# A change to a kernel

A Trainium2 kernel in raw Bass. Each change is traced through the code before it is run; then its result is given, and at the end why.

## The inputs

From the reference program:

~~~python
kernel_name = 'mk_xattn_seq_d4_seqx_r4_62b66b'
~~~

The reference program's inputs, by name, type and shape:

~~~text
x: float32 [4, 512, 256]
ctx_768: float32 [4, 64, 192]
L0_xattn_pre_w1: float32 [192, 256]
L0_xattn_pre_w2: float32 [256, 256]
L0_xattn_norm_w: float32 [4, 256]
L0_xattn_in_proj_w: float32 [4, 1024, 256]
L0_xattn_conv_w: float32 [4, 512, 4]
L0_xattn_conv_b: float32 [4, 512]
L0_xattn_x_proj_w: float32 [4, 48, 512]
L0_xattn_dt_proj_w: float32 [4, 512, 16]
L0_xattn_dt_proj_b: float32 [4, 512]
L0_xattn_A_log: float32 [4, 512, 16]
L0_xattn_D_param: float32 [4, 512]
L0_xattn_out_proj_w: float32 [4, 256, 512]
L0_xattn_final_norm_w: float32 [256]
L1_xattn_ln1_w: float32 [256]
L1_xattn_ln1_b: float32 [256]
L1_xattn_ln2_w: float32 [256]
L1_xattn_ln2_b: float32 [256]
L1_xattn_ln3_w: float32 [256]
L1_xattn_ln3_b: float32 [256]
L1_xattn_sa_qw: float32 [256, 256]
L1_xattn_sa_qb: float32 [256]
L1_xattn_sa_kw: float32 [256, 256]
L1_xattn_sa_kb: float32 [256]
L1_xattn_sa_vw: float32 [256, 256]
L1_xattn_sa_vb: float32 [256]
L1_xattn_sa_pw: float32 [256, 256]
L1_xattn_sa_pb: float32 [256]
L1_xattn_ca_qw: float32 [256, 256]
L1_xattn_ca_qb: float32 [256]
L1_xattn_ca_kw: float32 [256, 192]
L1_xattn_ca_kb: float32 [256]
L1_xattn_ca_vw: float32 [256, 192]
L1_xattn_ca_vb: float32 [256]
L1_xattn_ca_pw: float32 [256, 256]
L1_xattn_ca_pb: float32 [256]
L1_xattn_fc1_w: float32 [1024, 256]
L1_xattn_fc1_b: float32 [1024]
L1_xattn_fc2_w: float32 [256, 1024]
L1_xattn_fc2_b: float32 [256]
L2_xattn_wq1: float32 [256, 1024]
L2_xattn_wk1: float32 [256, 1024]
L2_xattn_wv1: float32 [256, 1024]
L2_xattn_wo1: float32 [1024, 256]
L2_xattn_g1: float32 [256]
L2_xattn_b1: float32 [256]
L2_xattn_wq2: float32 [256, 1024]
L2_xattn_wk2: float32 [192, 1024]
L2_xattn_wv2: float32 [192, 1024]
L2_xattn_wo2: float32 [1024, 256]
L2_xattn_g2: float32 [256]
L2_xattn_b2: float32 [256]
L2_xattn_w_ff: float32 [256, 2048]
L2_xattn_b_ff: float32 [2048]
L2_xattn_w_out: float32 [1024, 256]
L2_xattn_b_out: float32 [256]
L2_xattn_g3: float32 [256]
L2_xattn_b3: float32 [256]
L3_xattn_ln1_g: float32 [256]
L3_xattn_ln1_b: float32 [256]
L3_xattn_ln2_g: float32 [256]
L3_xattn_ln2_b: float32 [256]
L3_xattn_ln3_g: float32 [256]
L3_xattn_ln3_b: float32 [256]
L3_xattn_sa_wq: float32 [256, 1024]
L3_xattn_sa_wk: float32 [256, 1024]
L3_xattn_sa_wv: float32 [256, 1024]
L3_xattn_sa_wo: float32 [1024, 256]
L3_xattn_sa_bo: float32 [256]
L3_xattn_ca_wq: float32 [256, 1024]
L3_xattn_ca_wk: float32 [192, 1024]
L3_xattn_ca_wv: float32 [192, 1024]
L3_xattn_ca_wo: float32 [1024, 256]
L3_xattn_ca_bo: float32 [256]
L3_xattn_ff_w1: float32 [256, 2048]
L3_xattn_ff_b1: float32 [2048]
L3_xattn_ff_w2: float32 [1024, 256]
L3_xattn_ff_b2: float32 [256]
~~~

## The kernel

This version passes the check below. Parts that the changes do not touch are left out, as marked.

~~~python
import numpy as np
import concourse.bass as bass
from concourse import mybir
from contextlib import ExitStack
F32 = mybir.dt.float32
BF16 = mybir.dt.bfloat16
ALU = mybir.AluOpType
ACT = mybir.ActivationFunctionType
AX = mybir.AxisListType
P = 128
D = 256
KD = D // P
NB = 4
CTX = 192
EPS = 1e-5
START = 1
NPRE = 64
S0 = 512
T = NPRE + S0
HT = T // 2
NL = 4
NU = NL * NB
DI = 2 * D
KI = DI // P
DS = 16
# ... lines 26 to 34 left out
A_NORM = A_DTO + DI
A_CONV = A_NORM + KD
A_CB = A_CONV + KI * DC
A_DTB = A_CB + KI
A_LOG = A_DTB + KI
A_COLS = A_LOG + KI * DS
B_OUT = 0
# ... lines 42 to 64 stand in the diff
        def sb(name, shape, d=F32):
            return ctx.enter_context(nc.sbuf_tensor(name, shape, d))
        def sem(name):
            return ctx.enter_context(nc.semaphore(name))
        steps = []
        def step(name):
            steps.append(sem(name))
            return steps[-1]
        WA = sb("WA", [P, A_COLS])
        WB = sb("WB", [P, B_COLS])
# ... lines 75 to 79 left out
        HN = sb("HN", [P, KD, T])
        RSTD = sb("RSTD", [P, T])
        XPAD = sb("XPAD", [P, KI, PAD + T])
        E = XPAD[:, :, 0:T]
        LG = sb("LG", [P, KI, T])
        XS = sb("XS", [P, 2 * KI * T])
        ZS = sb("ZS", [P, 2 * KI * T])
        DT = sb("DT", [P, 2 * KI * T])
        DTX = sb("DTX", [P, 2 * KI * T])
        NEGA = sb("NEGA", [P, 2 * KI * DS])
        ALOG = sb("ALOG", [P, KI * DS])
        STK = sb("STK", [NBC, 2 * T], BF16)
        BCF = sb("BCF", [NXP, T])
# ... lines 93 to 101 stand in the diff
        s_h = sem("s_h")
        s_wa = sem("s_wa")
        s_wb = sem("s_wb")
        s_zero = step("s_zero")
        s_pmm = step("s_pmm")
        s_pact = step("s_pact")
        s_full = step("s_full")
        s_free = step("s_free")
        s_sq = step("s_sq")
        s_rstd = step("s_rstd")
        s_hn = step("s_hn")
# ... lines 113 to 116 left out
        s_bcf = step("s_bcf")
        s_stk = step("s_stk")
        s_sp = step("s_sp")
        s_dt = step("s_dt")
        s_bcs = step("s_bcs")
        s_da = step("s_da")
        s_u = step("s_u")
# ... lines 124 to 145 stand in the diff
                for s in steps:
                    sp.sem_inc(s, START)
        with nc.Block() as block:
            @block.sync
            def _(sp):
                sp.dma_start(ONES[:, :], ones).then_inc(s_const, 16)
                sp.dma_start(SELB[:, :], sel).then_inc(s_const, 16)
                sp.dma_start(FIN[:, :], fin_norm).then_inc(s_const, 16)
                sp.dma_start(hT[:, :, :].rearrange("p k (b t) -> p k b t", t=T)[:, 0, :, NPRE:T],
                             x_t[:, 0, :, :]).then_inc(s_h, 16)
                sp.dma_start(hT[:, :, :].rearrange("p k (b t) -> p k b t", t=T)[:, 1, :, NPRE:T],
# ... lines 157 to 173 stand in the diff
                pe.wait_ge(s_h, 64)
                ctx_in = XS[:, 0:2 * NB * NPRE].rearrange("p (k n) -> p k n", k=2)
                w1 = ZS[:, 0:2 * D].rearrange("p (k m) -> p k m", k=2)
                w2 = ZS[:, 2 * D:4 * D].rearrange("p (k m) -> p k m", k=2)
                for m in range(KD):
                    pe.matmul(Y[:, 512 * m:512 * m + 256], w1[:, 0, m * P:(m + 1) * P], ctx_in[:, 0, :],
                              start=True, stop=False)
# ... lines 181 to 183 left out
                mid = LG[:, 0:2, 0:256]
                for m in range(KD):
                    for k in range(KD):
                        mm = pe.matmul(Y[:, 1024 + 512 * m:1024 + 512 * m + 256], w2[:, k, m * P:(m + 1) * P],
                                       mid[:, k, :], start=(k == 0), stop=(k == KD - 1))
                    mm.then_inc(s_pmm, 1)
                w_in = WA[:, A_IN:A_XP].rearrange("p (k m) -> p k m", k=KD)
# ... lines 191 to 205 stand in the diff
                        for a in range(2):
                            mm = pe.matmul(PAIR[0:out_rows, a, 0:HT], lhs, rhs(a), start=start, stop=stop)
                        return mm
                    def cut(ap):
                        return lambda a: ap[:, a * HT:(a + 1) * HT]
                    def stack_half(p):
                        return lambda a: STK[:, bass.ds(p * T + a * HT, HT)]
                    def prep_step(kind, i):
                        use(kind, i)
                        if kind == "ms":
                            pe.wait_ge(s_sq, START + nxt + 1)
                            for k in range(KD):
                                mm = halves(P, ONES[:, :], cut(HN[:, k, :]), k == 0, k == KD - 1)
                        if kind == "xz":
                            if i == 0:
                                pe.wait_ge(s_wa, 16 * nxt + 16)
                                pe.wait_ge(s_hn, START + nxt + 1)
                            for k in range(KD):
                                mm = halves(P, w_in[:, k, i * P:(i + 1) * P], cut(HN[:, k, :]), k == 0, k == KD - 1)
                        if kind == "xp":
                            pe.wait_ge(s_xs, START + nxt + 1)
# ... lines 227 to 230 left out
                        if kind == "dt":
                            if i == 0:
                                pe.wait_ge(s_bcf, START + nxt + 1)
                            mm = halves(P, w_dto[:, i * P:(i + 1) * P], cut(BCF[NBC:NXP, :]), True, True)
                        mm.then_inc(s_full, 1)
                    def broadcast(s):
                        for j, kind in enumerate(("B", "C")):
                            use(kind, s)
                            if s == 0 and j == 0:
# ... lines 240 to 275 stand in the diff
                    mm.then_inc(s_full, 1)
            @block.scalar
            def _(act):
                links = [0]
                act.preload_act_table_set("silu_and_others")
                for m in range(KD):
                    act.wait_ge(s_pmm, START + m + 1)
                    act.activation(LG[:, m, 0:256], Y[:, 512 * m:512 * m + 256], ACT.Silu).then_inc(s_pact, 1)
                hv = hT[:, :, :].rearrange("p k (b t) -> p k b t", t=T)
                act.wait_ge(s_pmm, START + 2 * KD)
                for m in range(KD):
                    act.activation(hv[:, m, :, 0:NPRE],
# ... lines 288 to 297 stand in the diff
                    k0 = 9
                    step = [0]
                    def own(ins, wait=True):
                        step[0] += 1
                        ins.then_inc(s_ac, 1)
                        if wait:
                            act.wait_ge(s_ac, START + nxt * k0 + step[0])
# ... lines 305 to 313 stand in the diff
                    def prep_read(kind, i):
                        full(kind, i)
                        if kind == "ms":
                            own(act.activation(half(RSTD[:, :]), pair, ACT.Ln, bias=EPSC[:, 0:1]))
                            act.sem_inc(s_free, 1)
                            act.activation(RSTD[:, :], RSTD[:, :], ACT.Exp, scale=-0.5).then_inc(s_rstd, 1)
                        if kind == "xz" and i < KI:
                            act.activation(half(XPAD[:, i, PAD:PAD + T]), pair, ACT.Copy).then_inc(s_xi, 1)
# ... lines 322 to 328 stand in the diff
                            act.sem_inc(s_free, 1)
                        if kind == "xp":
                            act.activation(half(BCF[:, :]), PAIR[0:NXP, :, 0:HT], ACT.Copy).then_inc(s_bcf, 1)
                            act.wait_ge(s_bcf, START + nxt + 1)
                            act.sem_inc(s_free, 1)
                        if kind == "dt":
                            if i == 0:
                                act.wait_ge(s_conv, START + nxt * KI + KI)
                            bias = WA[:, A_DTB + i:A_DTB + i + 1]
                            act.activation(half(DT[:, bass.ds(off + i * T, T)]), pair, ACT.Relu, bias=bias)
                            own(act.activation(E[:, i, :].rearrange("p (a n) -> p a n", a=2), pair, ACT.Abs, bias=bias))
# ... lines 340 to 345 stand in the diff
                    def silus():
                        act.preload_act_table_set("silu_and_others")
                        act.wait_ge(s_conv, START + (nxt + 1) * KI)
                        own(act.activation(XS[:, bass.ds(off, KI * T)], XS[:, bass.ds(off, KI * T)], ACT.Silu), wait=False)
# ... lines 350 to 388 stand in the diff
                            silus()
                        if prep:
# ... lines 391 to 398 stand in the diff
                for b in range(NB):
                    act.wait_ge(s_tail, START + NU)
# ... lines 401 to 437 stand in the diff
                        ins.then_inc(s_dv, 1)
                        dve.wait_ge(s_dv, START + start + step[0])
                    def norm():
                        dve.wait_ge(s_rstd, START + nxt + 1)
                        dve.wait_ge(s_wa, 16 * nxt + 16)
                        for k in range(KD):
                            ins = dve.scalar_tensor_tensor(out=HN[:, k, :], in0=hT[:, k, bass.ds(hb, T)],
                                                           scalar=WA[:, A_NORM + k:A_NORM + k + 1],
                                                           in1=RSTD[:, :], op0=ALU.mult, op1=ALU.mult)
                        ins.then_inc(s_hn, 1)
                    def conv(c):
                        if c == 0:
                            own(dve.memset(XPAD[:, :, 0:PAD], 0.0))
                        dve.wait_ge(s_xi, START + nxt * KI + c + 1)
                        dst = XS[:, bass.ds(off + c * T, T)]
                        w = WA[:, A_CONV + c * DC:A_CONV + (c + 1) * DC]
                        own(dve.tensor_scalar(dst, XPAD[:, c, 0:T], w[:, 0:1], WA[:, A_CB + c:A_CB + c + 1], ALU.mult, ALU.add))
                        for j in range(1, DC):
                            ins = dve.scalar_tensor_tensor(out=dst, in0=XPAD[:, c, j:j + T], scalar=w[:, j:j + 1],
                                                           in1=dst, op0=ALU.mult, op1=ALU.add)
                            if j < DC - 1:
                                own(ins)
                        ins.then_inc(s_conv, 1)
                    def split_bc():
                        dve.wait_ge(s_bcf, START + nxt + 1)
                        stk = lambda r: STK[r * 32:(r + 1) * 32, bass.ds(npar * T, T)]
                        bc = BCF[0:NBC, :]
                        own(dve.tensor_copy(BCH[:, :], bc))
                        own(dve.tensor_tensor(bc, bc, BCH[:, :], ALU.subtract))
                        own(dve.tensor_copy(stk(0), BCH[0:32, :]))
                        own(dve.tensor_copy(BCH[:, :], bc))
                        own(dve.tensor_tensor(bc, bc, BCH[:, :], ALU.subtract))
                        own(dve.tensor_copy(stk(1), BCH[32:64, :]))
                        own(dve.tensor_copy(stk(2), BCF[64:96, :]))
                        dve.sem_inc(s_stk, 1)
                    def softplus():
                        dve.wait_ge(s_sp, START + nxt + 1)
                        dt = DT[:, bass.ds(off, KI * T)].rearrange("p (c t) -> p c t", c=KI)
                        for k in range(0, KI, KD):
                            e, ln, part = E[:, k:k + KD, :], LG[:, k:k + KD, :], HN[:, :, :]
                            own(dve.tensor_scalar(part, e, -0.5, 1.0, ALU.mult, ALU.add))
                            own(dve.tensor_tensor(part, part, e, ALU.mult))
                            own(dve.scalar_tensor_tensor(out=part, in0=e, scalar=EDGE, in1=part, op0=ALU.is_lt, op1=ALU.mult))
                            own(dve.scalar_tensor_tensor(out=ln, in0=e, scalar=EDGE, in1=ln, op0=ALU.is_ge, op1=ALU.mult))
                            own(dve.tensor_tensor(dt[:, k:k + KD, :], dt[:, k:k + KD, :], part, ALU.add))
                        own(dve.tensor_tensor(dt, dt, LG[:, :, :], ALU.add))
# ... lines 484 to 538 stand in the diff
                    for k in range(KD):
                        ins = dve.scalar_tensor_tensor(out=hT[:, k, b * T + NPRE:(b + 1) * T], in0=hT[:, k, b * T + NPRE:(b + 1) * T],
                                                       scalar=FIN[:, k:k + 1], in1=RSTD[:, 0:S0], op0=ALU.mult, op1=ALU.mult)
                    ins.then_inc(s_fin, 1)
CTX_C = CTX
NT = 3
NH = 16
HD = 64
HP = NH // 2
SC = 64
# ... lines 549 to 565 left out
def transformer_layers(nc, hT, IDENT, vecs, whp, wo, wff, ctx_t, ones, out):
    ctx = ExitStack()
    with ctx:
        def sb(name, shape, d=F32):
            return ctx.enter_context(nc.sbuf_tensor(name, shape, d))
        def sem(name):
            return ctx.enter_context(nc.semaphore(name))
        steps = []
        def step(name):
            steps.append(sem(name))
            return steps[-1]
        ONES = sb("ONES2", [P, P])
        EPSC = sb("EPSC2", [P, 1])
        VEC = sb("VEC", [P, V_COLS])
# ... lines 580 to 583 left out
        HN = sb("HN2", [P, KD, NB * S0])
# ... lines 585 to 591 left out
        KB = sb("KB", [P, NB, P])
        VB = sb("VB", [P, NB, P])
# ... lines 594 to 598 left out
        PS = ctx.enter_context(nc.psum_tensor("PS", [P, 8, 512], F32))
# ... lines 600 to 617 left out
        s_hn = step("t_normed")
# ... lines 619 to 655 left out
        with nc.Block() as block:
            @block.sync
            def _(sp):
                for s in steps:
                    sp.sem_inc(s, START)
        with nc.Block() as block:
            @block.sync
            def _(sp):
                sp.dma_start(ONES[:, :], ones).then_inc(s_const, 16)
                sp.dma_start(CTX[:, :, :], ctx_t.rearrange("p (k n) -> p k n", k=KD)).then_inc(s_const, 16)
                def pair(l, cross, h2, sub, first):
                    if not first:
                        sp.wait_ge(s_whpu, START + l * 2 * HP + cross * HP + h2 * 2 + sub - 1)
# ... lines 669 to 671 left out
                def layer(l, first):
                    if not first:
                        sp.wait_ge(s_x, START + l * XADD)
                    sp.dma_start(VEC[:, :], vecs[bass.ds(l, 1), :, :].rearrange("o p c -> (o p) c")).then_inc(s_vec, 16)
                    if first:
                        pair(0, 0, 0, 0, True)
                        pair(0, 0, 0, 1, True)
                    sp.dma_start(WFF[:, :], wff[bass.ds(l, 1), :, :].rearrange("o p c -> (o p) c")).then_inc(s_wff, 16)
                    with sp.Fori(1 if first else 0, 2 * HP // 2) as h2:
                        for sub in range(2):
                            pair(l, 0, h2, sub, False)
# ... lines 683 to 685 left out
                sp.wait_ge(s_x, START + NT * XADD)
                sp.dma_start(out[:, 0, :, :], xv[:, 0, :, :]).then_inc(s_out, 16)
                sp.dma_start(out[:, 1, :, :], xv[:, 1, :, :]).then_inc(s_out, 16)
                sp.wait_ge(s_out, 32)
            @block.gpsimd
            def _(pool):
# ... lines 692 to 694 left out
                def load_wo(n):
                    pool.dma_start(WO[:, :], wo[bass.ds(n, 1), :, :].rearrange("o p c -> (o p) c")).then_inc(s_wo, 16)
# ... lines 697 to 704 left out
            def _(pe):
# ... lines 706 to 717 left out
                def self_body(l, h2, sub, b):
                    it = l * HP * NB + h2 * 2 * NB + sub * NB + b
                    w = wq[sub]
                    for j in range(3):
                        if j == 0:
                            pe.wait_ge(s_hn, START + (3 * l + 1) * NB)
# ... lines 724 to 772 left out
                def cross_pair(l, h2, sub):
                    it = l * HP + h2 * 2 + sub
                    w = wq[sub]
                    pe.wait_ge(s_hn, START + (3 * l + 2) * NB)
# ... lines 777 to 831 left out
                def project(l, cross):
                    pe.wait_ge(s_wo, 16 * (2 * l + cross + 1))
                    if cross:
                        pe.wait_ge(s_ca, START + (l + 1) * HP * NB)
                    else:
                        pe.wait_ge(s_at, START + (l + 1) * HP * NB)
                    for b in range(NB):
                        for m in range(KD):
                            for h in range(HP):
                                mm = pe.matmul(PS[:, 2 * b + m, :], wo_s[:, h, m * P:(m + 1) * P],
                                               ATT[:, (h * NB + b) * S0:(h * NB + b + 1) * S0], start=(h == 0), stop=(h == HP - 1))
                            mm.then_inc(s_op, 1)
                def feed_forward(l):
                    with pe.Fori(0, NB) as b:
                        it = l * NB + b
                        def first(f):
                            if f == 0:
                                pe.wait_ge(s_wff, 16 * l + 16)
                                pe.wait_ge(s_hn, START + (3 * l + 3) * NB)
# ... lines 851 to 887 left out
            def _(act):
                act.wait_ge(s_zero, START + 3)
                def norm_all(l, w):
# ... lines 891 to 894 left out
                    for b in range(NB):
# ... lines 896 to 898 left out
                        act.activation(LRS[:, b, :], LRS[:, b, :], ACT.Exp, scale=-0.5).then_inc(s_rstd, 1)
# ... lines 900 to 914 left out
                def cross_pair(l, h2, sub):
# ... lines 916 to 918 left out
                    for j in range(2):
                        r = slice(j * HD, (j + 1) * HD)
                        ins = act.activation(KB[r, :, r], PS[r, 7, 0:NB * SC].rearrange("p (b m) -> p b m", b=NB), ACT.Identity,
                                             bias=VEC[r, bass.ds(V_BK + HP + hp, 1)])
                    ins.then_inc(s_ck, 1)
                    for j in range(2):
                        r, c = slice(j * HD, (j + 1) * HD), slice(j * HD, (j + 1) * HD)
                        ins = act.activation(VB[r, :, c], PS[r, 6, :].rearrange("p (b m) -> p b m", b=NB)[:, :, c], ACT.Copy)
# ... lines 927 to 968 left out
            def _(dve):
# ... lines 970 to 972 left out
                def norm_all(l, w):
# ... lines 974 to 977 left out
                    for b in range(NB):
                        dve.wait_ge(s_mean, START + n + b + 1)
                        for k in range(KD):
                            ins = dve.tensor_tensor(HN[:, k, b * S0:(b + 1) * S0], xv[:, k, b, :], PS[:, b, :], ALU.subtract)
                        ins.then_inc(s_cent, 1)
                    step = 0
                    for b in range(NB):
# ... lines 985 to 991 left out
                        for k in range(KD):
# ... lines 993 to 995 left out
                            ins = dve.tensor_scalar(v, v, VEC[:, c:c + 1], None, ALU.add)
# ... lines 997 to 1024 left out
                def cross_pair(l, h2, sub):
# ... lines 1026 to 1029 left out
                    def own(ins):
                        step[0] += 1
                        ins.then_inc(s_dv, 1)
                        dve.wait_ge(s_dv, START + start + step[0])
# ... lines 1034 to 1065 left out
                def add(l, w):
                    for b in range(NB):
                        for m in range(KD):
                            dve.wait_ge(s_op, START + (2 * l + w) * NB * KD + b * KD + m + 1)
                            c = V_BO + w * KD + m
                            dve.scalar_tensor_tensor(out=xv[:, m, b, :], in0=PS[:, 2 * b + m, :], scalar=VEC[:, c:c + 1],
                                                     in1=xv[:, m, b, :], op0=ALU.add, op1=ALU.add).then_inc(s_x, 1)
# ... lines 1073 to 1102 left out
def build(nc, a, out):
    ctx = ExitStack()
    with ctx:
        hT = ctx.enter_context(nc.sbuf_tensor("stream", [P, KD, NB * T], F32))
        IDENT = ctx.enter_context(nc.sbuf_tensor("ident_sb", [P, P], F32))
        s_id = ctx.enter_context(nc.semaphore("s_ident"))
        with nc.Block() as block:
            @block.sync
            def _(sp):
# ... lines 1112 to 1124 left out
def _mamba_arrays(w):
    wa, wb = [], []
# ... lines 1127 to 1134 left out
def _layer_arrays(kw):
# ... lines 1136 to 1138 left out
    layers.append(dict(
# ... lines 1140 to 1145 left out
        scale=(D // NH) ** -0.5))
    h = lambda n: kw["L2_xattn_" + n]
    layers.append(dict(
# ... lines 1149 to 1151 left out
        scale=HD ** -0.5))
# ... lines 1153 to 1168 left out
def kernel(**inputs):
# ... lines 1170 to 1173 left out
    wa, wb = _mamba_arrays(w)
# ... lines 1175 to 1198 left out
~~~

## The check

Each version is built for the chip and then run in the instruction-level simulator with its race detector on. The run must end, and the outputs must be finite and agree with the reference within bounds. A version can fail by a data race, a semaphore race, a deadlock, NaN or inf, wrong values, a read of memory that it has not written, or a refusal by the build. The simulator fills memory that was never written with NaN and refuses most reads of bytes that still belong to an earlier tile.

## Change 1, to the kernel above

~~~diff
--- before.py
+++ after.py
@@ -42,23 +42,36 @@
 B_D = B_OUT + KI * D
 B_COLS = B_D + KI
 NXZ = 2 * KI
-def window_uses(scan, prep):
-    uses = []
-    for s in range(-1, DS):
-        if scan and s + 1 < DS:
-            uses += [("B", s + 1), ("C", s + 1)]
-        if prep and s >= 0:
-            uses += [u for at, u in PREP_SLOTS if at == s]
-    if scan:
-        uses += [("O", m) for m in range(KD)]
-    return uses
+HK = KI // 2
+HC = HK * T
+NJ = 2 * DS
+NDA = 4
+NUH = 6
+SLOT = [j % 6 for j in range(12)] + [j % 5 for j in range(NJ - 12)]
+BEFORE = [max(i for i in range(-NJ, j) if SLOT[i % NJ] == SLOT[j]) for j in range(NJ)]
+YSEG = [(0, 512), (512, 1024), (1024, HC)]
+YHALF = 1536
 PREP_SLOTS = ([(0, ("ms", 0))] + [(1 + m, ("xz", m)) for m in range(NXZ)]
               + [(11, ("xp", 0))] + [(12, ("dt", c)) for c in range(2)]
               + [(13, ("dt", c)) for c in range(2, KI)])
-PREP_USES = window_uses(False, True)
-BOTH_USES = window_uses(True, True)
-SCAN_USES = window_uses(True, False)
-YSEG = [(a, min(a + 512, KI * T)) for a in range(0, KI * T, 512)]
+END_SLOTS = [(2, ("O", 0)), (4, ("O", 1))]
+def window_uses(scan, prep, end):
+    uses = [("B", 0), ("C", 0)] if scan else []
+    for s in range(DS):
+        if scan and s + 1 < DS:
+            uses += [("B", s + 1), ("C", s + 1)]
+        if prep:
+            uses += [u for at, u in PREP_SLOTS if at == s]
+        if end:
+            uses += [u for at, u in END_SLOTS if at == s]
+    return uses
+N_PREP = len(PREP_SLOTS)
+N_END = len(END_SLOTS)
+N_SCAN = 2 * DS
+def before(n, prep, scan, end):
+    if isinstance(n, int):
+        return prep * min(n + 1, NU) + scan * min(max(n, 0), NU) + end * max(n - 1, 0)
+    return prep * (n + 1) + scan * n + end * (n - 1)
 def mamba_stack(nc, hT, IDENT, wa, wb, x_t, ctx_t, pre_w, sel, ones, fin_norm):
     ctx = ExitStack()
     with ctx:
@@ -93,9 +106,9 @@
         BCH = sb("BCH", [NBC, T], BF16)
         BB = sb("BB", [P, 2, T])
         CB = sb("CB", [P, 2, T])
-        DA = sb("DA", [P, 2, KI * T])
-        UH = sb("UH", [P, 3, KI * T])
-        Y = ctx.enter_context(nc.psum_tensor("Y", [P, 5 * 512], F32))
+        DA = sb("DA", [P, NDA, HC])
+        UH = sb("UH", [P, NUH, HC])
+        Y = ctx.enter_context(nc.psum_tensor("Y", [P, 2 * YHALF], F32))
         PAIR = ctx.enter_context(nc.psum_tensor("PAIR", [P, 2, 512], F32))
         pair = PAIR[:, :, 0:HT]
         s_const = sem("s_const")
@@ -124,22 +137,24 @@
         s_scan = step("s_scan")
         s_hc = step("s_hc")
         s_y = step("s_y")
+        s_gate = step("s_gate")
+        s_add = step("s_add")
+        s_oc = step("s_oc")
         s_yv = step("s_yv")
         s_tail = step("s_tail")
         s_dv = step("s_dv")
         s_ac = step("s_ac")
         s_fin = step("s_fin")
+        ALL = NU * (N_PREP + N_SCAN + N_END)
         def half(ap):
             return ap.rearrange("p (a n) -> p a n", a=2)
-        def uses_of(scan, prep):
-            return BOTH_USES if scan and prep else SCAN_USES if scan else PREP_USES
-        def base_of(n, scan):
-            return 0 if not scan else len(PREP_USES) + n * len(BOTH_USES)
         def windows(eng, body):
-            body(0, False, True)
-            with eng.Fori(0, NU - 1) as n:
-                body(n, True, True)
-            body(NU - 1, True, False)
+            body(-1, False, True, False)
+            body(0, True, True, False)
+            with eng.Fori(1, NU - 1) as n:
+                body(n, True, True, True)
+            body(NU - 1, True, False, True)
+            body(NU, False, False, True)
         with nc.Block() as block:
             @block.sync
             def _(sp):
@@ -157,17 +172,23 @@
                              x_t[:, 1, :, :]).then_inc(s_h, 16)
                 sp.dma_start(XS[:, 0:2 * NB * NPRE], ctx_t).then_inc(s_h, 16)
                 sp.dma_start(ZS[:, 0:2 * 2 * D], pre_w).then_inc(s_h, 16)
-                def load(n, first):
-                    if not first:
+                def layer(w, n):
+                    return w[bass.ds(n // NB, 1), :, :].rearrange("o p c -> (o p) c")
+                def load_a(n):
+                    if not isinstance(n, int) or n:
                         sp.wait_ge(s_dt, START + n)
-                    sp.dma_start(WA[:, :], wa[n // NB]).then_inc(s_wa, 16)
-                load(0, True)
-                sp.dma_start(WB[:, :], wb[0]).then_inc(s_wb, 16)
-                with sp.Fori(1, NU) as n:
-                    sp.wait_ge(s_dt, START + n)
-                    sp.dma_start(WA[:, :], wa[bass.ds(n // NB, 1), :, :].rearrange("o p c -> (o p) c")).then_inc(s_wa, 16)
-                    sp.wait_ge(s_tail, START + n)
-                    sp.dma_start(WB[:, :], wb[bass.ds(n // NB, 1), :, :].rearrange("o p c -> (o p) c")).then_inc(s_wb, 16)
+                    sp.dma_start(WA[:, :], layer(wa, n)).then_inc(s_wa, 16)
+                def load_b(n):
+                    if not isinstance(n, int) or n:
+                        sp.wait_ge(s_tail, START + n)
+                    sp.dma_start(WB[:, :], layer(wb, n)).then_inc(s_wb, 16)
+                load_a(0)
+                load_b(0)
+                load_a(1)
+                with sp.Fori(2, NU) as n:
+                    load_a(n)
+                    load_b(n - 1)
+                load_b(NU - 1)
             @block.tensor
             def _(pe):
                 pe.wait_ge(s_const, 48)
@@ -191,15 +212,15 @@
                 w_xp = WA[:, A_XP:A_DTO].rearrange("p (k m) -> p k m", k=KI)
                 w_dto = WA[NBC:NXP, A_DTO:A_NORM]
                 w_out = WB[:, B_OUT:B_D].rearrange("p (k m) -> p k m", k=KI)
-                def body(n, scan, prep):
-                    uses, base = uses_of(scan, prep), base_of(n, scan)
+                def body(n, scan, prep, end):
+                    uses, base = window_uses(scan, prep, end), before(n, N_PREP, N_SCAN, N_END)
                     par = n % 2
-                    nxt = n + 1 if scan else 0
+                    nxt = n + 1
                     npar = nxt % 2
                     done = [0]
                     def use(kind, i):
                         assert uses[done[0]] == (kind, i)
-                        if scan or done[0]:
+                        if scan or end or done[0]:
                             pe.wait_ge(s_free, START + base + done[0])
                         done[0] += 1
                     def halves(out_rows, lhs, rhs, start, stop):
@@ -240,36 +261,46 @@
                                 pe.wait_ge(s_stk, START + n + 1)
                             halves(P, SEL[:, (2 * s + j) * P:(2 * s + j + 1) * P], stack_half(par),
                                    True, True).then_inc(s_full, 1)
+                    def add_up(s, h, first_of):
+                        j = 2 * s + h
+                        pe.wait_ge(s_hc, START + first_of * NJ + j + 1)
+                        for a, b in YSEG:
+                            mm = pe.matmul(Y[:, h * YHALF + a:h * YHALF + b], IDENT[:, :], UH[:, SLOT[j], a:b],
+                                           start=(s == 0), stop=(s == DS - 1))
+                        mm.then_inc(s_y, 1)
+                    def project(m):
+                        use("O", m)
+                        if m == 0:
+                            pe.wait_ge(s_yv, START + n)
+                            pe.wait_ge(s_wb, 16 * n)
+                        for k in range(KI):
+                            mm = halves(P, w_out[:, k, m * P:(m + 1) * P], cut(LG[:, k, :]), k == 0, k == KI - 1)
+                        mm.then_inc(s_full, 1)
                     if scan:
                         broadcast(0)
                     for s in range(DS):
                         if scan and s + 1 < DS:
                             broadcast(s + 1)
+                        if end and s == 0:
+                            for h in range(2):
+                                add_up(DS - 1, h, n - 1)
                         if prep:
                             for at, u in PREP_SLOTS:
                                 if at == s:
                                     prep_step(*u)
-                        if scan:
-                            pe.wait_ge(s_hc, START + n * DS + s + 1)
-                            if s == 0:
-                                pe.wait_ge(s_yv, START + n)
-                            for a, b in YSEG:
-                                mm = pe.matmul(Y[:, a:b], IDENT[:, :], UH[:, s % 3, a:b], start=(s == 0), stop=(s == DS - 1))
-                            mm.then_inc(s_y, 1)
-                    if scan:
-                        pe.wait_ge(s_wb, 16 * n + 16)
-                        pe.wait_ge(s_yv, START + n + 1)
-                        for m in range(KD):
-                            use("O", m)
-                            for k in range(KI):
-                                mm = halves(P, w_out[:, k, m * P:(m + 1) * P], cut(UH[:, 1, k * T:(k + 1) * T]),
-                                            k == 0, k == KI - 1)
-                            mm.then_inc(s_full, 1)
+                        if end:
+                            for at, (_, m) in END_SLOTS:
+                                if at == s:
+                                    project(m)
+                        if scan and s:
+                            if s == 1 and end:
+                                pe.wait_ge(s_gate, START + n)
+                            for h in range(2):
+                                add_up(s - 1, h, n)
                 windows(pe, body)
-                nu = len(PREP_USES) + (NU - 1) * len(BOTH_USES) + len(SCAN_USES)
                 for b in range(NB):
                     pe.wait_ge(s_sq, START + NU + b + 1)
-                    pe.wait_ge(s_free, START + nu + b)
+                    pe.wait_ge(s_free, START + ALL + b)
                     for k in range(KD):
                         for a in range(2):
                             mm = pe.matmul(PAIR[:, a, 0:256], ONES[:, :], HN[:, k, a * 256:(a + 1) * 256], start=(k == 0), stop=(k == KD - 1))
@@ -288,10 +319,10 @@
                                    Y[:, 1024 + 512 * m:1024 + 512 * m + 256].rearrange("p (b t) -> p b t", b=NB),
                                    ACT.Copy).then_inc(s_pact, 1)
                 act.preload_act_table_set("natural_log_exp_and_others")
-                def body(n, scan, prep):
-                    uses, base = uses_of(scan, prep), base_of(n, scan)
+                def body(n, scan, prep, end):
+                    uses, base = window_uses(scan, prep, end), before(n, N_PREP, N_SCAN, N_END)
                     par = n % 2
-                    nxt = n + 1 if scan else 0
+                    nxt = n + 1
                     npar = nxt % 2
                     off = npar * (KI * T)
                     hb = (nxt % NB) * T
@@ -305,9 +336,9 @@
                     def full(kind, i):
                         act.wait_ge(s_full, START + base + uses.index((kind, i)) + 1)
                     def squares():
-                        if scan:
-                            act.wait_ge(s_tail, START + n)
-                        else:
+                        if end:
+                            act.wait_ge(s_tail, START + n - 1)
+                        if not scan:
                             act.wait_ge(s_pact, START + 2 * KD)
                             act.wait_ge(s_h, 64)
                         act.activation(HN[:, :, :], hT[:, :, bass.ds(hb, T)], ACT.Square).then_inc(s_sq, 1)
@@ -322,7 +353,7 @@
                             act.wait_ge(s_xi, START + nxt * KI + i + 1)
                             act.sem_inc(s_free, 1)
                         if kind == "xz" and i >= KI:
-                            if i == KI and scan:
+                            if i == KI and end:
                                 act.wait_ge(s_yv, START + n)
                             act.activation(half(ZS[:, bass.ds(off + (i - KI) * T, T)]), pair, ACT.Copy).then_inc(s_z, 1)
                             act.wait_ge(s_z, START + nxt * KI + i - KI + 1)
@@ -340,6 +371,8 @@
                             act.sem_inc(s_free, 1)
                             if i == KI - 1:
                                 own(act.activation(E[:, :, :], E[:, :, :], ACT.Exp, scale=-1.0))
+                                if end:
+                                    act.wait_ge(s_tail, START + n)
                                 own(act.activation(ALOG[:, :], WA[:, A_LOG:A_COLS], ACT.Exp))
                                 act.activation(NEGA[:, bass.ds(npar * (KI * DS), KI * DS)], ALOG[:, :], ACT.Copy, scale=-1.0)
                                 act.activation(LG[:, :, :], E[:, :, :], ACT.Ln, bias=1.0).then_inc(s_sp, 1)
@@ -350,39 +383,43 @@
                         own(act.activation(ZS[:, bass.ds(off, KI * T)], ZS[:, bass.ds(off, KI * T)], ACT.Silu))
                         act.sem_inc(s_xs, 1)
                         act.preload_act_table_set("natural_log_exp_and_others")
-                    def bc_copy(s):
-                        for j, (kind, dst) in enumerate((("B", BB), ("C", CB))):
-                            full(kind, s)
-                            if j == 0:
-                                if s >= 2:
-                                    act.wait_ge(s_u, START + n * DS + s - 1)
-                                else:
-                                    act.wait_ge(s_u, START + n * DS)
-                            else:
-                                if s >= 2:
-                                    act.wait_ge(s_hc, START + n * DS + s - 1)
-                                else:
-                                    act.wait_ge(s_hc, START + n * DS)
-                            act.activation(half(dst[:, s % 2, :]), pair, ACT.Copy).then_inc(s_bcs, 1)
-                            act.wait_ge(s_bcs, START + (n * DS + s) * 2 + j + 1)
-                            act.sem_inc(s_free, 1)
-                    def decay(s):
-                        if s >= 2:
-                            act.wait_ge(s_scan, START + n * DS + s - 1)
-                        else:
-                            act.wait_ge(s_scan, START + n * DS)
-                        for c in range(KI):
-                            ins = act.activation(DA[:, s % 2, c * T + 1:(c + 1) * T],
-                                                 DT[:, bass.ds(par * (KI * T) + c * T + 1, T - 1)], ACT.Exp,
-                                                 scale=NEGA[:, bass.ds(par * (KI * DS) + c * DS + s, 1)])
+                    def bc_copy(s, j):
+                        kind, dst, user = (("B", BB, s_u), ("C", CB, s_hc))[j]
+                        full(kind, s)
+                        if s or end:
+                            act.wait_ge(user, START + n * NJ + 2 * (s - 1))
+                        act.activation(half(dst[:, s % 2, :]), pair, ACT.Copy).then_inc(s_bcs, 1)
+                        act.wait_ge(s_bcs, START + (n * DS + s) * 2 + j + 1)
+                        act.sem_inc(s_free, 1)
+                    def decay(s, h):
+                        j = 2 * s + h
+                        if j >= NDA or end:
+                            act.wait_ge(s_scan, START + n * NJ + j - NDA + 1)
+                        for c in range(HK):
+                            cc = h * HK + c
+                            ins = act.activation(DA[:, j % NDA, c * T + 1:(c + 1) * T],
+                                                 DT[:, bass.ds(par * (KI * T) + cc * T + 1, T - 1)], ACT.Exp,
+                                                 scale=NEGA[:, bass.ds(par * (KI * DS) + cc * DS + s, 1)])
                         ins.then_inc(s_da, 1)
+                    def state(s):
+                        for h in range(2):
+                            bc_copy(s, h)
+                            decay(s, h)
+                    def out_copy(m):
+                        full("O", m)
+                        if m:
+                            act.wait_ge(s_add, START + (n - 1) * KD + m)
+                        elif prep:
+                            act.wait_ge(s_hn, START + n + 2)
+                        act.activation(half(RSTD[:, :]), pair, ACT.Copy).then_inc(s_oc, 1)
+                        act.wait_ge(s_oc, START + (n - 1) * KD + m + 1)
+                        act.sem_inc(s_free, 1)
                     if scan:
                         act.wait_ge(s_dt, START + n + 1)
-                        bc_copy(0)
-                        decay(0)
+                        state(0)
                     for s in range(DS):
                         if scan and s + 1 < DS:
-                            bc_copy(s + 1)
+                            state(s + 1)
                         if prep and s == 0:
                             squares()
                         if prep and s == 10:
@@ -391,8 +428,10 @@
                             for at, u in PREP_SLOTS:
                                 if at == s:
                                     prep_read(*u)
-                        if scan and s + 1 < DS:
-                            decay(s + 1)
+                        if end:
+                            for at, (_, m) in END_SLOTS:
+                                if at == s:
+                                    out_copy(m)
                     assert not prep or step[0] == k0, step
                 act.wait_ge(s_zero, START + 2)
                 windows(act, body)
@@ -401,37 +440,36 @@
                     if b:
                         act.wait_ge(s_fin, START + b)
                     act.activation(HN[:, :, 0:S0], hT[:, :, b * T + NPRE:(b + 1) * T], ACT.Square).then_inc(s_sq, 1)
-                    act.wait_ge(s_full, START + len(PREP_USES) + (NU - 1) * len(BOTH_USES) + len(SCAN_USES) + b + 1)
+                    act.wait_ge(s_full, START + ALL + b + 1)
                     act.activation(RSTD[:, 0:S0].rearrange("p (a n) -> p a n", a=2), PAIR[:, :, 0:256], ACT.Ln,
                                    bias=EPSC[:, 0:1]).then_inc(s_free, 1)
-                    act.wait_ge(s_free, START + len(PREP_USES) + (NU - 1) * len(BOTH_USES) + len(SCAN_USES) + b + 1)
+                    act.wait_ge(s_free, START + ALL + b + 1)
                     act.activation(RSTD[:, 0:S0], RSTD[:, 0:S0], ACT.Exp, scale=-0.5).then_inc(s_rstd, 1)
             @block.gpsimd
             def _(pool):
                 pool.memset(EPSC[:, :], EPS).then_inc(s_zero, 1)
                 pool.memset(DA[:, :, :], 0.0).then_inc(s_zero, 1)
-                def body(n, scan, prep):
+                def body(n, scan, prep, end):
                     if not scan:
                         return
-                    for s in range(DS):
-                        pool.wait_ge(s_scan, START + n * DS + s + 1)
-                        pool.wait_ge(s_bcs, START + (n * DS + s) * 2 + 2)
-                        h = UH[:, s % 3, :].rearrange("p (c t) -> p c t", c=KI)
-                        pool.tensor_tensor(h, h, CB[:, s % 2, :].unsqueeze(1).broadcast_to([P, KI, T]),
+                    for j in range(NJ):
+                        pool.wait_ge(s_scan, START + n * NJ + j + 1)
+                        pool.wait_ge(s_bcs, START + (n * DS + j // 2) * 2 + 2)
+                        h = UH[:, SLOT[j], :].rearrange("p (c t) -> p c t", c=HK)
+                        pool.tensor_tensor(h, h, CB[:, (j // 2) % 2, :].unsqueeze(1).broadcast_to([P, HK, T]),
                                            ALU.mult).then_inc(s_hc, 1)
                 windows(pool, body)
             @block.vector
             def _(dve):
-                def body(n, scan, prep):
-                    uses, base = uses_of(scan, prep), base_of(n, scan)
+                def body(n, scan, prep, end):
                     par = n % 2
-                    nxt = n + 1 if scan else 0
+                    nxt = n + 1
                     npar = nxt % 2
                     off = npar * (KI * T)
+                    eoff = off
                     hb = (nxt % NB) * T
-                    vb = (n % NB) * T
-                    k_scan, k_prep = KI, 32
-                    start = 0 if not scan else k_prep + n * (k_scan + k_prep)
+                    k_prep, k_end = 32, KI
+                    start = before(n, k_prep, 0, k_end)
                     step = [0]
                     def own(ins):
                         step[0] += 1
@@ -484,55 +522,61 @@
                         own(dve.tensor_tensor(DTX[:, bass.ds(off, KI * T)], DT[:, bass.ds(off, KI * T)],
                                               XS[:, bass.ds(off, KI * T)], ALU.mult))
                         dve.sem_inc(s_dt, 1)
-                    def drive(s):
-                        dve.wait_ge(s_bcs, START + (n * DS + s) * 2 + 1)
-                        if s >= 3:
-                            dve.wait_ge(s_y, START + n * DS + s - 2)
-                        elif s != 1:
-                            dve.wait_ge(s_y, START + n * DS)
-                        if s == 1:
-                            dve.wait_ge(s_tail, START + n)
-                        u = UH[:, s % 3, :].rearrange("p (c t) -> p c t", c=KI)
-                        dve.tensor_tensor(u, DTX[:, bass.ds(par * (KI * T), KI * T)].rearrange("p (c t) -> p c t", c=KI),
-                                          BB[:, s % 2, :].unsqueeze(1).broadcast_to([P, KI, T]), ALU.mult).then_inc(s_u, 1)
-                    def recur(s):
-                        dve.wait_ge(s_u, START + n * DS + s + 1)
-                        dve.wait_ge(s_da, START + n * DS + s + 1)
-                        dve.tensor_tensor_scan(UH[:, s % 3, :], DA[:, s % 2, :], UH[:, s % 3, :], 0.0,
+                    def drive(j):
+                        dve.wait_ge(s_bcs, START + (n * DS + j // 2) * 2 + 1)
+                        if BEFORE[j] >= 0 or end:
+                            dve.wait_ge(s_y, START + n * NJ + BEFORE[j] + 1)
+                        u = UH[:, SLOT[j], :].rearrange("p (c t) -> p c t", c=HK)
+                        x = DTX[:, bass.ds(par * (KI * T) + (j % 2) * HC, HC)].rearrange("p (c t) -> p c t", c=HK)
+                        dve.tensor_tensor(u, x, BB[:, (j // 2) % 2, :].unsqueeze(1).broadcast_to([P, HK, T]),
+                                          ALU.mult).then_inc(s_u, 1)
+                    def recur(j):
+                        dve.wait_ge(s_u, START + n * NJ + j + 1)
+                        dve.wait_ge(s_da, START + n * NJ + j + 1)
+                        dve.tensor_tensor_scan(UH[:, SLOT[j], :], DA[:, j % NDA, :], UH[:, SLOT[j], :], 0.0,
                                                ALU.mult, ALU.add).then_inc(s_scan, 1)
+                    def gate():
+                        dve.wait_ge(s_y, START + n * NJ)
+                        dve.wait_ge(s_wb, 16 * n)
+                        for c in range(KI):
+                            y = (c // HK) * YHALF + (c % HK) * T
+                            own(dve.scalar_tensor_tensor(out=LG[:, c, :], in0=XS[:, bass.ds(eoff + c * T, T)],
+                                                         scalar=WB[:, B_D + c:B_D + c + 1], in1=Y[:, y:y + T],
+                                                         op0=ALU.mult, op1=ALU.add))
+                        dve.sem_inc(s_gate, 1)
+                        dve.tensor_tensor(LG[:, :, :], LG[:, :, :],
+                                          ZS[:, bass.ds(eoff, KI * T)].rearrange("p (c t) -> p c t", c=KI),
+                                          ALU.mult).then_inc(s_yv, 1)
+                    def add(m):
+                        dve.wait_ge(s_oc, START + (n - 1) * KD + m + 1)
+                        h = hT[:, m, bass.ds(((n - 1) % NB) * T, T)]
+                        dve.tensor_tensor(h, h, RSTD[:, :], ALU.add).then_inc(s_add, 1)
+                        dve.wait_ge(s_add, START + (n - 1) * KD + m + 1)
+                        if m == KD - 1:
+                            dve.sem_inc(s_tail, 1)
                     if scan:
                         dve.wait_ge(s_dt, START + n + 1)
                         drive(0)
+                        drive(1)
                     for s in range(DS):
                         if scan:
-                            if s + 1 < DS:
-                                drive(s + 1)
-                            recur(s)
-                        if prep:
-                            if s == 0:
-                                norm()
-                            if 3 <= s < 3 + KI:
-                                conv(s - 3)
-                            if s == 12:
-                                split_bc()
-                            if s == 15:
-                                softplus()
-                    if scan:
-                        dve.wait_ge(s_y, START + (n + 1) * DS)
-                        dve.wait_ge(s_wb, 16 * n + 16)
-                        for c in range(KI):
-                            seg = slice(c * T, (c + 1) * T)
-                            src = bass.ds(par * (KI * T) + c * T, T)
-                            own(dve.scalar_tensor_tensor(out=UH[:, 1, seg], in0=XS[:, src], scalar=WB[:, B_D + c:B_D + c + 1],
-                                                         in1=Y[:, seg], op0=ALU.mult, op1=ALU.add))
-                        dve.tensor_tensor(UH[:, 1, :], UH[:, 1, :], ZS[:, bass.ds(par * (KI * T), KI * T)], ALU.mult).then_inc(s_yv, 1)
-                        for m in range(KD):
-                            dve.wait_ge(s_full, START + base + uses.index(("O", m)) + 1)
-                            ins = dve.tensor_tensor(half(hT[:, m, bass.ds(vb, T)]), half(hT[:, m, bass.ds(vb, T)]), pair, ALU.add)
-                            ins.then_inc(s_free, 1)
-                        dve.wait_ge(s_free, START + base + len(uses))
-                        dve.sem_inc(s_tail, 1)
-                    assert step[0] == (k_scan if scan else 0) + (k_prep if prep else 0), step
+                            for j in (2 * s, 2 * s + 1):
+                                if j + 2 < NJ:
+                                    drive(j + 2)
+                                recur(j)
+                        if prep and s == 0:
+                            norm()
+                        if end and s == 1:
+                            gate()
+                        if end and s in (3, 5):
+                            add((s - 3) // 2)
+                        if prep and 6 <= s < 6 + KI:
+                            conv(s - 6)
+                        if prep and s == 12:
+                            split_bc()
+                        if prep and s == 15:
+                            softplus()
+                    assert step[0] == (k_end if end else 0) + (k_prep if prep else 0), step
                 windows(dve, body)
                 for b in range(NB):
                     dve.wait_ge(s_rstd, START + NU + b + 1)
~~~

### Trace

1. Hunks in order.
   - Constants: HK, HC=1152, NJ=32, NDA=4, NUH=6, SLOT, BEFORE, YSEG, YHALF, END_SLOTS, `window_uses`, `before`.
   - Memory: DA, UH and Y are reshaped, and s_gate, s_add, s_oc are new.
   - `windows`: now runs -1, 0, a loop over 1..14, 15, 16.
   - Sync: WA/WB loads reordered.
   - PE: `add_up` lags one state; `project` reads LG inside the next window.
   - ACT: `bc_copy` per kind (B or C) and `decay` per half, `out_copy` into RSTD, new s_tail waits.
   - Pool: 32 half multiplies.
   - DVE: half drives and scans, `gate` into LG, `add` from RSTD, conv moved to s=6..9.

2. Space. T=576. DA is 2·2304·4=18432 B before and 4·1152·4=18432 B after; UH is 27648 B both times. Y has 3072 fp32, which is 6 banks, and PAIR has 2: all 8. YSEG cuts at 512 and 1024, and YHALF=1536 is a bank edge, so each matmul stays in one bank, as the Trainium skill's PSUM page demands. Each bank has one accumulation group, opened at s=0.

3. Counts. N_PREP=14, N_SCAN=32, N_END=2. Base for n=-1 is 0; n=0 gives 14; n=1 gives 28+32=60; n=15 gives 224+480+28; n=16 gives 224+512+30. ALL=768 equals the last base plus 2. PE order (broadcast, prep, project) matches `window_uses`, and so does ACT order (state, prep_read, out_copy). DVE `own`: conv 13 + split 7 + softplus 12 = 32 if DC=4 as before; gate gives 4 = k_end.

4. Slots. j=0..11 use 0-5 twice; j=12..31 cycle 0-4, ending 27:0, 28:1, 29:2, 30:3, 31:4. BEFORE[0]=-5, [3]=-2, [4]=-1, [5]=-21, [11]=5, [12]=6, [16]=10, [17]=12. `dve.wait_ge(s_y, START + n * NJ + BEFORE[j] + 1)` is thus the add of the slot's last user. Window 0 skips only negative entries, when the slots are fresh and fully written by drive.

5. Does drive running ahead deadlock with the lagged add?
   - Window n, s=0: drive(3) needs the old j=30, added by PE at `if end and s == 0` after broadcast(1). That broadcast needs bc_copy(1), whose waits on s_u and s_hc are START+n·32, both from the previous window. Free.
   - s=1: drive(4) needs s=2's B copy and the old j=31. ACT's decay(4) needs recur(0), issued earlier. Gate follows recur(3). PE waits for s_gate only after broadcast(2) and xz 0, the latter needing norm from DVE s=0. No cycle.
   - s=3: drive(8) needs add_up(1,0), behind project(0), which needs s_yv from DVE s=1. Free.
   - s=5: drive(12) needs y of 6, at PE s=4 behind project(1); out_copy(1) needs add(0) at DVE s=3. Free.
   - s=7: drive(17) needs y of 12, at PE s=7; its scan is at DVE s=6.
   - s=12: drive(27) needs y of 22, at PE s=12 behind dt 0 and 1; ACT's reads need s_conv (conv ends at s=9) and decay(27)'s recur(23). Free.
   - s=14: drive(31) needs y of 26, at PE s=14. Silus at ACT s=10 need decay(23)'s recur(19), and conv(3) at DVE s=9. Nothing circles.

6. DA and BB/CB reuse. decay(j) waits s_scan n·32+j-3, exactly scan j-4. BB[s%2] was used by s-2, last index 2s-3, so count 2(s-1) matches; CB uses s_hc the same way. s=0 with end gives n·32-2, the old j=29. The pool memset of DA precedes via s_zero.

7. Y. Gate waits s_y n·32, so every old add has landed. The next start=True waits `pe.wait_ge(s_gate, START + n)`; gate n is the n-th increment, after `own` waited out the last read. Window 0 has no such wait: the earlier readers are the preamble's ACT copies, and squares waits s_pact START+4 before ACT proceeds to decays that PE depends on through s_hc. Gate takes one PSUM input, so it is legal on VectorE. Column (c//2)·1536+(c%2)·576 matches the half layout.

8. LG. Who else holds it when gate writes at s=1? Softplus of the prior window ended on this engine with `own`; the prior project finished before s_oc and add. PE then reads LG after s_yv. ACT's Ln at s=13 is held by the new `act.wait_ge(s_tail, START + n)`, which follows both adds. Closed.

9. XS and ZS. eoff = off is the parity of n-1, hence of n+1 too. ZS of unit n+1 is written from xz i=KI at s=5 behind s_yv START+n. XS is written by conv from s=6, after gate's awaited reads on DVE. This explains the shift of conv.

10. RSTD, the riskiest sharing. ms writes it at s=0, norm reads it; out_copy(0) waits s_hn START+n+2, which is norm for unit n+1. out_copy(1) waits add(0). The next window's ms comes after s_tail START+n at dt. Window 16's out_copy(0) has prep False and so no direct wait: is it ordered after add(1) of window 15? That window has no dt step either. However, ACT's bc_copy(15,0) there waits s_u 28 counts in, and drive(27) is issued at DVE s=12, after `dve.wait_ge(s_add, ...)` at s=5. Ordered. The final norm waits s_tail START+16.

11. HN and hT. Squares now waits only s_tail n-1; can softplus still use HN? `act.wait_ge(s_dt, START + n + 1)` before state(0) covers it. Batch (n+1)%4 was last added in window n-2, whose s_tail count is n-2, below the waited n-1.

12. Loads. WA's order is a0, b0, a1, then a(n), b(n-1). load_b(n) waits s_tail n, after gate and project of unit n-1 read WB; gate n waits 16n, the n-th load. load_a(n+1), needed in window n, sits behind load_b(n-1), which needs s_tail n-1 from window n-1. No cycle, and no later load can feed an earlier wait, since a WA load waits for that reader's s_dt and a WB load for that reader's tail.

13. PAIR. out_copy awaits s_oc before `act.sem_inc(s_free, 1)`; DVE no longer touches it. Pool touches only SBUF.

14. Nothing found fails. The riskiest new access is out_copy's write of RSTD between norm and the next ms, closed by s_hn START+n+2 and s_tail START+n, and in the last window by the s_u chain. The forecast is a pass, with residual risk in unseen builder handling of register expressions.

Verdict before the run: it passes the check (chance of passing: 88 in 100).

### Result

The version passed the check.

## Why change 1 passed

A near version deadlocked:

~~~text
DeadlockException: Deadlock detected!
simulate(): machine quiescent with 6 timeline(s) still parked — deadlock:
  Core 0: SP waits for DVE, DVE waits for SP.
  The program has branches, so an instruction said to be still to come may never run.
  Core 0: SP is stuck at I-7704 (FusedRegOps, just before kernel.py:185): s_tail (Sem131) is 1 and must be >= 2. DVE I-4359 (EventSemaphore, just before kernel.py:525) would add 1, but comes 81 instructions after I-7835, where DVE is stuck; 2 more instructions would add to it.
[cut]
~~~

From that version to this one:

~~~diff
--- before.py
+++ after.py
@@ -173,15 +173,21 @@
                 sp.dma_start(XS[:, 0:2 * NB * NPRE], ctx_t).then_inc(s_h, 16)
                 sp.dma_start(ZS[:, 0:2 * 2 * D], pre_w).then_inc(s_h, 16)
-                def load(n, first):
-                    if not first:
+                def layer(w, n):
+                    return w[bass.ds(n // NB, 1), :, :].rearrange("o p c -> (o p) c")
+                def load_a(n):
+                    if not isinstance(n, int) or n:
                         sp.wait_ge(s_dt, START + n)
-                    sp.dma_start(WA[:, :], wa[n // NB]).then_inc(s_wa, 16)
-                load(0, True)
-                sp.dma_start(WB[:, :], wb[0]).then_inc(s_wb, 16)
-                with sp.Fori(1, NU) as n:
-                    sp.wait_ge(s_dt, START + n)
-                    sp.dma_start(WA[:, :], wa[bass.ds(n // NB, 1), :, :].rearrange("o p c -> (o p) c")).then_inc(s_wa, 16)
-                    sp.wait_ge(s_tail, START + n)
-                    sp.dma_start(WB[:, :], wb[bass.ds(n // NB, 1), :, :].rearrange("o p c -> (o p) c")).then_inc(s_wb, 16)
+                    sp.dma_start(WA[:, :], layer(wa, n)).then_inc(s_wa, 16)
+                def load_b(n):
+                    if not isinstance(n, int) or n:
+                        sp.wait_ge(s_tail, START + n)
+                    sp.dma_start(WB[:, :], layer(wb, n)).then_inc(s_wb, 16)
+                load_a(0)
+                load_b(0)
+                load_a(1)
+                with sp.Fori(2, NU) as n:
+                    load_a(n)
+                    load_b(n - 1)
+                load_b(NU - 1)
             @block.tensor
             def _(pe):
~~~

The weakest point is the order of SP's loads. The tail of unit n-1 now comes in window n, after that window's `norm()`. Window 1 prepares unit 2, so DVE at s=0 waits `dve.wait_ge(s_wa, 16 * nxt + 16)`, which is 48, the third WA load. Only later does `add(m)` run, at s=3 and s=5, and only the second call, with m == KD - 1, raises s_tail.

The near version kept the old loop. At n=1 it loads WA[1], making s_wa 32, and then parks on `sp.wait_ge(s_tail, START + n)`, which is 2, before it can reach the third WA load. DVE needs that load before it can raise s_tail. The message agrees: s_tail "is 1 and must be >= 2", and DVE's increment "comes 81 instructions after I-7835, where DVE is stuck". The message as printed does not name DVE's wait; it is likely the s_wa one. In the older kernel the tail of unit 0 followed the scan of window 0, with no third WA load needed first.

Here `load_a(n)` precedes `load_b(n - 1)`: load_a(2) waits only s_dt 3, raised in window 0, and load_b(1) then waits for s_tail 2. gate needs 16n on s_wb, whose n-th load waits for the tail of window n-1. The rule, from the code and the message: a queue must not wait on an event that needs a load it has yet to issue.

The trace in hindsight. The forecast was right. Step 12 decided it: it found that load_a(n+1) sits behind load_b(n-1), whose tail comes in window n-1, so no cycle forms. The recount agrees: window 1 needs 48 on s_wa, and load_a(2) is issued before load_b(1).

One remark is wrong: step 9 says that the XS reuse explains the shift of conv, but gate runs at s=1 with its reads awaited, so conv from s=3 on the same engine would have followed it as well; the verdict does not rest on this. The bases 14, 60, 732 and 766, ALL=768, and the BEFORE entries recount as written.

Step 3 rested on a left-out line for DC=4. Step 14's doubt about register expressions in the builder is settled for the build and the simulator; a chip was not run.

To carry over. When a change moves a unit's tail into a later pipeline window, recheck each loading queue that waits on that tail: the loads which the later window needs before the tail must be issued ahead of that wait.
